# A change to a kernel

A Trainium2 kernel in raw Bass for eight cores. Each change is traced through the code before it is run; then its result is given, and at the end why.

## The inputs

From the reference program:

~~~python
kernel_name = 'mk_seq_postln_d1_jaxref_2048_bd54ba'
def setup_inputs(seed: int = 0):
    np.random.seed(seed)
    _w = jnp.asarray
    def _L0_attn_setup():
        import jax, jax.numpy as jnp
        import numpy as np
        B, T, D = (4, 2048, 2048)
        HS, NH, NG = (128, 16, 4)
        R = NH // NG
        key = jax.random.key(seed)
        ks = jax.random.split(key, 8)
        s = 0.02
        return {'x': jax.random.normal(ks[0], (B, T, D), dtype=jnp.float32), 'WQ': jax.random.normal(ks[1], (HS * NH, D), dtype=jnp.float32) * s, 'bQ': jax.random.normal(ks[2], (HS * NH,), dtype=jnp.float32) * s, 'WK': jax.random.normal(ks[3], (HS * NG, D), dtype=jnp.float32) * s, 'bK': jax.random.normal(ks[4], (HS * NG,), dtype=jnp.float32) * s, 'WV': jax.random.normal(ks[5], (HS * NG, D), dtype=jnp.float32) * s, 'bV': jax.random.normal(ks[6], (HS * NG,), dtype=jnp.float32) * s, 'proj': jax.random.normal(ks[7], (HS * NH, D), dtype=jnp.float32) * s}
    _L0_attn_in = _L0_attn_setup()
    def _L0_ffn_setup():
        import jax, jax.numpy as jnp
        import numpy as np
        HIDDEN = 2048
        INTER = 5632
        B, S = (2, 2048)
        def _ternary(key, shape):
            return jax.random.randint(key, shape, -1, 2).astype(jnp.float32)
        key = jax.random.key(seed)
        ks = jax.random.split(key, 7)
        x = jax.random.normal(ks[0], (B, S, HIDDEN), dtype=jnp.float32)
        gate_w = _ternary(ks[1], (INTER, HIDDEN))
        up_w = _ternary(ks[2], (INTER, HIDDEN))
        down_w = _ternary(ks[3], (HIDDEN, INTER))
        gate_s = jax.random.uniform(ks[4], (INTER,), minval=0.01, maxval=0.1, dtype=jnp.float32)
        up_s = jax.random.uniform(ks[5], (INTER,), minval=0.01, maxval=0.1, dtype=jnp.float32)
        down_s = jax.random.uniform(ks[6], (HIDDEN,), minval=0.01, maxval=0.1, dtype=jnp.float32)
        return {'x': x, 'gate_w': gate_w, 'up_w': up_w, 'down_w': down_w, 'gate_s': gate_s, 'up_s': up_s, 'down_s': down_s}
    _L0_ffn_in = _L0_ffn_setup()
    _d = {
        "L0_attn_x": _L0_attn_in["x"],
        "L0_attn_WQ": _L0_attn_in["WQ"],
        "L0_attn_bQ": _L0_attn_in["bQ"],
        "L0_attn_WK": _L0_attn_in["WK"],
        "L0_attn_bK": _L0_attn_in["bK"],
        "L0_attn_WV": _L0_attn_in["WV"],
        "L0_attn_bV": _L0_attn_in["bV"],
        "L0_attn_proj": _L0_attn_in["proj"],
        "L0_ffn_gate_w": _L0_ffn_in["gate_w"],
        "L0_ffn_up_w": _L0_ffn_in["up_w"],
        "L0_ffn_down_w": _L0_ffn_in["down_w"],
        "L0_ffn_gate_s": _L0_ffn_in["gate_s"],
        "L0_ffn_up_s": _L0_ffn_in["up_s"],
        "L0_ffn_down_s": _L0_ffn_in["down_s"],
    }
    _x0 = _d["L0_attn_x"]
    _d["L0_attn_x"] = jax.random.normal(jax.random.fold_in(jax.random.key(seed), 1), (2, 4096, 2048), dtype=_x0.dtype)
    del _x0
    return _d
~~~

## The kernel

This version passes the check below. Parts that the changes do not touch are left out, as marked.

~~~python
import math
import numpy as np
import ml_dtypes
import concourse.bass as bass
import concourse.mybir as mybir
from concourse.bass_utils import run_bass_kernel_spmd
F32 = mybir.dt.float32
BF16 = mybir.dt.bfloat16
AF = mybir.ActivationFunctionType
OP = mybir.AluOpType
AX = mybir.AxisListType
D = 2048
CT = 16
DQ = 512
T = 4096
NQ = 1024
NT = 8
IT = 44
EPS = 1e-5
RSQ = math.sqrt(128.0)
# ... lines 21 to 23 left out
class Prog:
    def __init__(self, nc):
# ... lines 26 to 29 left out
        self.own = {"tensor": "pe", "vector": "ve", "scalar": "se", "gpsimd": "ge"}
    def sem(self, name):
# ... lines 32 to 35 left out
    def op(self, eng, fn, waits=(), inc=True):
        name = self.sem(self.own[eng]) if inc else None
        self.q[eng].append((fn, [w for w in waits if w is not None], name, 1))
        if not inc:
            return None
        self.cnt[name] += 1
        return (name, self.cnt[name])
    def pe(self, fn, waits=(), inc=False):
        return self.op("tensor", fn, waits, inc)
    def ve(self, fn, waits=(), inc=True):
        return self.op("vector", fn, waits, inc)
    def se(self, fn, waits=(), inc=True):
        return self.op("scalar", fn, waits, inc)
    def dma(self, eng, fn, sem, waits=()):
        name = self.sem(sem)
        self.q[eng].append((fn, [w for w in waits if w is not None], name, 16))
        self.cnt[name] += 16
        return (name, self.cnt[name])
    def wait(self, eng, waits):
        self.q[eng].append((None, [w for w in waits if w is not None], None, 0))
    def emit(self):
        with self.nc.Block() as blk:
            for eng, items in self.q.items():
                def body(e, items=items):
                    seen = {}
                    for fn, waits, name, k in items:
                        for s, v in waits:
                            if seen.get(s, 0) < v:
                                e.wait_ge(self.sems[s], v)
                                seen[s] = v
                        if fn is not None:
                            ins = fn(e)
                            if name is not None:
                                ins.then_inc(self.sems[name], k)
                start = {"sync": blk.sync, "gpsimd": blk.gpsimd, "scalar": blk.scalar,
                                 "tensor": blk.tensor, "vector": blk.vector}[eng]
                start(body)
def build_program():
    nc = bass.Bass("TRN2", target_bir_lowering=False)
    def din(name, shape, dt=F32):
        return nc.dram_tensor(name, shape, dt, kind="ExternalInput").ap()
    xT = din("xT", [NT, 128, CT, 512])
    xq = din("xq", [NT, 128, D])
    wkd = din("wkd", [128, CT, DQ])
    wvd = din("wvd", [128, CT, DQ])
    wqd = din("wqd", [CT, 128, 4, DQ])
    prd = din("prd", [4, 4, 128, 4, 512])
    gud = din("gud", [IT, 128, 2, CT, 128])
    dnd = din("dnd", [4, 11, 128, 4, 512])
    bkd = din("bkd", [128, 4])
    bqd = din("bqd", [128, 4, 4])
    bqr = din("bqr", [4, DQ])
    bvr = din("bvr", [1, DQ])
    gsd = din("gsd", [128, IT])
    usd = din("usd", [128, IT])
    dsd = din("dsd", [1, D])
    mskd = din("mskd", [128, 512], BF16)
    idbd = din("idbd", [128, 128], BF16)
    outd = nc.dram_tensor("outd", [NQ, D], F32, kind="ExternalOutput").ap()
    x1fd = nc.dram_tensor("x1fd", [NQ, D], F32, kind="Internal").ap()
    out_r = outd.rearrange("(q p) o -> q p o", p=128)
    x1f_r = x1fd.rearrange("(q p) o -> q p o", p=128)
# ... lines 98 to 133 stand in the diff
        t = sb(name, shape, dt, o)
        o += -(-math.prod(shape) * size // 32) * 32 / KB
        return t
    gsc = small("gsc", [IT])
    usc = small("usc", [IT])
    bkc = small("bkc", [4])
    bqc = small("bqc", [4])
    bq16 = small("bq16", [4, 4])
    idb = small("idb", [128], BF16, 2)
    mx = small("mx", [2, 8])
    nmx = small("nmx", [NT])
    sm = small("sm", [NT, 2])
    rec = small("rec", [NT])
    st = small("st", [2, 4, 6])
    mv = small("mv", [2, 2])
    ve_ = small("vpe", [2])
    lnv = small("lnv", [2])
    rstd = small("rstd", [2])
    st2 = sb("st2", [NT, 4, 6], F32, 204)
    mv2 = sb("mv2", [NT, 2], F32, 205)
    lv2 = sb("lv2", [NT, 3], F32, 205.25)
    assert o <= 207.8
    bank = [nc.alloc_psum_tensor("pb%d" % i, [128, 512], F32) for i in range(8)]
# ... lines 157 to 419 stand in the diff
            tm = P.pe(lambda e, d=d: e.transpose(
# ... lines 421 to 552 stand in the diff
    t_out = []
    gate_end = [t_h[IT - 1][0], t_h[IT - 1][1]]
    def down(ch):
# ... lines 556 to 569 stand in the diff
        for it in range(cut):
            s = ch * 11 + it // 4
            for tt in range(NT):
                hw = t_h[IT - 5] if it == 0 else (t_h[IT - 1] if it == IT - 4 else [])
                tm = mm(tt, it, [t_dT[s], bf[tt] if it == 0 else None, *hw], it % 4 == 3 and tt == NT - 1)
            if it % 4 == 3:
                t_dT_free[s] = tm
                if s + 8 < 44:
                    load_dT(s + 8, [tm])
        t_st = [None] * NT
        for tt in range(NT):
            for it in range(cut, IT):
                s = ch * 11 + it // 4
                hw = t_h[IT - 1] if it == IT - 4 else []
                tm = mm(tt, it, [t_dT[s], *hw] if it % 4 == 0 else (), it == IT - 1)
            t_st[tt] = bf[tt] = P.ve(lambda e, tt=tt: e.scalar_tensor_tensor(
                out=y2[:, tt, ch * 512:(ch + 1) * 512], in0=bank[tt][:], scalar=1.0,
                in1=dsb[ch % 2][:], op0=OP.mult, op1=OP.mult), [tm, t_ds[ch], *(gate_end if ch == 0 else ())])
            if ch == 3:
                ta = P.ve(lambda e, tt=tt: e.tensor_add(
                    y2[:, tt, ch * 512:(ch + 1) * 512], y2[:, tt, ch * 512:(ch + 1) * 512],
                    x1r[:, tt, :]), [t_st[tt], t_x1r])
                tb = P.ve(lambda e, tt=tt: e.bn_stats(
                    out=st2[:, tt, ch, :], in_=y2[:, tt, ch * 512:(ch + 1) * 512]), [ta])
                t1 = P.ve(lambda e, tt=tt: e.bn_aggr(
                    out=mv2[:, tt, :], in_=st2[:, tt].rearrange("p a s -> p (a s)")), [tb])
                t1 = P.ve(lambda e, tt=tt: e.tensor_scalar(
                    out=lv2[:, tt, 0:1], in0=mv2[:, tt, 1:2], scalar1=float(EPS), scalar2=None,
                    op0=OP.add), [t1])
                t1 = P.se(lambda e, tt=tt: e.activation(
                    out=lv2[:, tt, 1:2], in_=lv2[:, tt, 0:1], func=AF.Ln), [t1])
                t1 = P.se(lambda e, tt=tt: e.activation(
                    out=lv2[:, tt, 2:3], in_=lv2[:, tt, 1:2], func=AF.Exp, scale=-0.5), [t1])
                npart = 4 if tt == NT - 1 else 1
                w = D // npart
                for q in range(npart):
                    tn = P.ve(lambda e, tt=tt, q=q, w=w: e.tensor_scalar(
                        out=y2[:, tt, q * w:(q + 1) * w], in0=y2[:, tt, q * w:(q + 1) * w],
                        scalar1=mv2[:, tt, 0:1], scalar2=lv2[:, tt, 2:3],
                        op0=OP.subtract, op1=OP.mult), [t1])
                    t_out.append(P.dma("sync", lambda e, tt=tt, q=q, w=w: e.dma_start(
                        out=out_r[tt][:, q * w:(q + 1) * w], in_=y2[:, tt, q * w:(q + 1) * w]),
                        "out", [tn]))
        s0 = ch * 11 + cut // 4
        for s in range(s0, ch * 11 + 11):
            t_dT_free[s] = tm
            if s + 8 < 44:
                load_dT(s + 8, [tm])
        if ch < 3:
            for tt in range(NT):
                t_add[tt] = P.ve(lambda e, tt=tt: e.tensor_add(
                    y2[:, tt, ch * 512:(ch + 1) * 512], y2[:, tt, ch * 512:(ch + 1) * 512],
                    x1r[:, tt, :]), [t_st[tt], t_x1r])
                P.ve(lambda e, tt=tt: e.bn_stats(
                    out=st2[:, tt, ch, :], in_=y2[:, tt, ch * 512:(ch + 1) * 512]), [t_add[tt]])
    for ch in range(4):
        down(ch)
    P.wait("sync", [t_out[-1]])
# ... lines 628 to 632 left out
def kernel(L0_attn_x, L0_attn_WQ, L0_attn_bQ, L0_attn_WK, L0_attn_bK,
# ... lines 634 to 642 left out
    wkd = con(WK.reshape(DQ, CT, 128).transpose(2, 1, 0))
    wvd = con(WV.reshape(DQ, CT, 128).transpose(2, 1, 0))
    wqd = con(WQ.reshape(4, DQ, CT, 128).transpose(2, 3, 0, 1))
    prd = con(proj.reshape(4, 4, 128, 4, 512).transpose(1, 3, 2, 0, 4))
    g4 = arr(L0_ffn_gate_w).reshape(IT, 128, CT, 128).transpose(0, 3, 2, 1)
    u4 = arr(L0_ffn_up_w).reshape(IT, 128, CT, 128).transpose(0, 3, 2, 1)
    gud = con(np.stack([g4, u4], axis=2))
    dnd = con(arr(L0_ffn_down_w).reshape(4, 512, 11, 4, 128).transpose(0, 2, 4, 3, 1))
    bQ = arr(L0_attn_bQ)
    shared = dict(
        wkd=wkd, wvd=wvd, wqd=wqd, prd=prd, gud=gud, dnd=dnd,
        bkd=con(arr(L0_attn_bK).reshape(4, 128).T),
        bqd=con(bQ.reshape(4, 4, 128).transpose(2, 1, 0)),
        bqr=con(bQ.reshape(4, DQ)),
        bvr=con(arr(L0_attn_bV).reshape(1, DQ)),
        gsd=con(arr(L0_ffn_gate_s).reshape(IT, 128).T),
        usd=con(arr(L0_ffn_up_s).reshape(IT, 128).T),
        dsd=con(arr(L0_ffn_down_s).reshape(1, D)),
        idbd=np.eye(128, dtype=f32).astype(ml_dtypes.bfloat16))
    in_maps = []
    for c in range(8):
# ... lines 664 to 666 left out
        xb = x[b].reshape(NT, 4, 128, D)[:, tiles].reshape(NT, 512, CT, 128)
# ... lines 668 to 671 left out
        in_maps.append(dict(shared, xT=xTc, xq=con(x[b][own].reshape(NT, 128, D)), mskd=con(m)))
# ... lines 673 to 679 left out
~~~

## The check

Each version is built for the chip and then run in the instruction-level simulator with its race detector on. The run must end, and the outputs must be finite and agree with the reference within bounds. A version can fail by a data race, a semaphore race, a deadlock, NaN or inf, wrong values, a read of memory that it has not written, or a refusal by the build. The simulator fills memory that was never written with NaN and refuses most reads of bytes that still belong to an earlier tile. The race detector takes semaphore waits and drains, with what follows from them, as order. Queue order serves between TensorE's matmuls and transposes, except in the row-tile case below; on another engine it does not order a compute instruction's write after an earlier compute instruction's read, whatever the distance. It also counts as data races, when nothing orders them, two engines on one PSUM bank and 32-partition quadrant, reads included; two matmuls from different row tiles of one tiling mode into one bank and quadrant; and two Pool instructions in which different Q7 cores both read or both write the same 16 partitions, the cores being counted from each operand's start partition. A wait on an engine's compute instruction covers its earlier compute instructions. Most reads of SBUF or PSUM bytes last written under another tensor's name are refused, padding included.

## Change 1, to the kernel above

~~~diff
--- before.py
+++ after.py
@@ -98,36 +98,40 @@
     x1f_c = x1fd.rearrange("(q p) o -> p q o", p=128)
     def sb(name, shape, dt, kb):
         return nc.alloc_sbuf_tensor_at(name, [128] + shape, dt, offset=BASE + int(kb * KB))
-    kT = [sb("kTl", [4, 4, 512], BF16, 152), sb("kTh", [4, 4, 512], BF16, 32)]
-    vv = [sb("vvl", [16, 512], BF16, 168), sb("vvh", [16, 512], BF16, 48)]
-    xown = sb("xown", [CT, 512], BF16, 0)
-    stg = [sb("stg0", [4, 512], F32, 16), sb("stg1", [4, 512], F32, 24)]
-    wk = sb("wk", [CT, DQ], BF16, 64)
-    wv = sb("wv", [CT, DQ], BF16, 80)
-    wqs = sb("wqs", [CT, DQ], BF16, 96)
-    xch = [sb("xch0", [CT, 512], BF16, 112), sb("xch1", [CT, 512], BF16, 128)]
+    KV = [80, 88, 96, 104, 112, 120, 24, 16]
+    kT = [sb("kT%d" % j, [4, 512], BF16, KV[j]) for j in range(NT)]
+    vv = [sb("vv%d" % j, [4, 512], BF16, KV[j] + 4) for j in range(NT)]
+    wk = sb("wk", [CT, DQ], BF16, 0)
+    wv = sb("wv", [CT, DQ], BF16, 64)
+    wqs = sb("wqs", [CT, DQ], BF16, 152)
+    xown = sb("xown", [CT, 512], BF16, 16)
+    xown4 = sb("xown4", [CT, 128], BF16, 192)
+    xch = [sb("xch0", [CT, 512], BF16, 32), sb("xch1", [CT, 512], BF16, 48)]
+    stg = [sb("stg%d" % i, [4, 512], F32, 168 + 8 * i) for i in range(3)]
+    pjs = sb("pjs", [4, D], BF16, 128)
     qT = sb("qT", [4, NQ], BF16, 144)
-    pjs = sb("pjs", [4, D], BF16, 184)
-    NSC = [7, 8]
-    sc = [sb("sc0", [7, 512], F32, 64), sb("sc1", [8, 512], F32, 78)]
-    x1b = [sb("x1b0", [D], BF16, 96), sb("x1b1", [D], BF16, 100)]
-    pt = [sb("pt%d" % i, [4, 128], BF16, 104 + i) for i in range(4)]
-    zn = sb("zn", [512], BF16, 108)
-    zT = [sb("zT0", [4, 128], BF16, 110), sb("zT1", [4, 128], BF16, 111)]
-    pp = [sb("pp0", [7, 512], BF16, 112), sb("pp1", [8, 512], BF16, 119)]
-    y1 = [sb("y10", [D], F32, 128), sb("y11", [D], F32, 136)]
-    x1T = sb("x1T", [CT, NQ], BF16, 0)
+    qn = [sb("qn0", [DQ], BF16, 205), sb("qn1", [DQ], BF16, 196)]
+    LSC = [sb("lsc0", [4, 512], F32, 32), sb("lsc1", [3, 512], F32, 40)]
+    LPP = [sb("lpp0", [4, 512], BF16, 184), sb("lpp1", [3, 512], BF16, 188)]
+    LZN = sb("lzn", [512], BF16, 46)
+    USC = sb("usc_", [8, 512], F32, 152)
+    UPP = sb("upp", [8, 512], BF16, 184)
+    UZN = sb("uzn", [512], BF16, 78)
+    x1b = sb("x1b", [D], BF16, 74)
+    y1 = [sb("y10", [D], F32, 168), sb("y11", [D], F32, 176)]
+    pt = [sb("pt%d" % i, [4, 128], BF16, 192 + i) for i in range(4)]
+    zT = [sb("zT%d" % i, [4, 128], BF16, 196 + i) for i in range(4)]
+    x1T = [sb("x1T0", [CT, 512], BF16, 0), sb("x1T1", [CT, 512], BF16, 16)]
     gu = [sb("gu%d" % i, [2, CT, 128], BF16, 32 + 8 * i) for i in range(4)]
-    hT = sb("hT", [IT, NQ], BF16, 64)
+    hT = [sb("hT0", [IT, 512], BF16, 64), sb("hT1", [IT, 512], BF16, 108)]
     dT = [sb("dT%d" % i, [4, 512], BF16, 152 + 4 * i) for i in range(8)]
-    sil = [sb("sil%d" % i, [512], F32, 184 + 2 * i) for i in range(4)]
+    sil = [sb("sil%d" % i, [512], F32, 200 + 2 * i) for i in range(2)]
     y2 = sb("y2", [NT, D], F32, 0)
     x1r = sb("x1r", [NT, 512], F32, 184)
     dsb = [sb("dsb0", [512], F32, 200), sb("dsb1", [512], F32, 202)]
     bvb = sb("bvb", [DQ], F32, 200)
     bqb = sb("bqb", [DQ], F32, 202)
     msk = sb("msk", [512], BF16, 204)
-    qn = sb("qn", [DQ], BF16, 205)
     o = 206.0
     def small(name, shape, dt=F32, size=4):
         nonlocal o
@@ -157,263 +161,290 @@
     bankb = [b[:].bitcast(BF16) for b in bank]
     P = Prog(nc)
     bf = [None] * 8
+    t_wk, t_wv = [None] * CT, [None] * CT
+    t_x = [[None] * CT for _ in range(NT)]
+    def load_piece(dst, src, lo, hi, sem, table, waits=()):
+        tk = P.dma("gpsimd", lambda e: e.dma_start(out=dst[:, lo:hi, :], in_=src[:, lo:hi, :]),
+                   sem, waits)
+        for ct in range(lo, hi):
+            table[ct] = tk
+    def load_x(j, waits):
+        for p in range(4):
+            load_piece(xch[j % 2], xT[j], 4 * p, 4 * p + 4, "x%d_%d" % (j % 2, p), t_x[j],
+                       waits if p == 0 else ())
+    cuts0 = [0, 1, 2, 4, 6, 8, 10, 12, 14, 16]
+    for p, (lo, hi) in enumerate(zip(cuts0, cuts0[1:])):
+        load_piece(wk, wkd, lo, hi, "wk%d" % p, t_wk)
+        load_piece(xch[0], xT[0], lo, hi, "xa%d" % p, t_x[0])
+        load_piece(wv, wvd, lo, hi, "wv%d" % p, t_wv)
+    load_x(1, [t_x[0][10]])
     t_c = {}
-    for nm, dst, src in (("bkc", bkc[:], bkd), ("bq16", bq16[:], bqd), ("idb", idb[:], idbd),
-                         ("msk", msk[:], mskd), ("gsc", gsc[:], gsd), ("usc", usc[:], usd),
-                         ("bvb", bvb[:], bvr.broadcast_to([128, DQ])),
-                         ("bqr", stg[0][:], bqr.unsqueeze(0).broadcast_to([128, 4, DQ]))):
-        t_c[nm] = P.dma("sync", lambda e, dst=dst, src=src: e.dma_start(out=dst, in_=src), "c_" + nm)
-    t = P.ve(lambda e: e.tensor_reduce(bqc[:], bq16[:], axis=AX.X, op=OP.add), [t_c["bq16"]])
-    t_bqc = t
-    t = P.ve(lambda e: e.tensor_add(stg[0][:, 0:2, :], stg[0][:, 0:2, :], stg[0][:, 2:4, :]),
-             [t_c["bqr"]])
-    t_bqb = P.ve(lambda e: e.tensor_add(bqb[:], stg[0][:, 0, :], stg[0][:, 1, :]), [t])
-    NP = [8] + [4] * 7
-    t_wk, t_wv = [], []
-    t_x = [[None] * CT for _ in range(NT)]
-    def load_x(j, p, waits):
-        n = CT // NP[j]
-        tk = P.dma("gpsimd", lambda e: e.dma_start(
-            out=xch[j % 2][:, p * n:(p + 1) * n, :], in_=xT[j][:, p * n:(p + 1) * n, :]),
-            "x%d_%d" % (j % 2, p), waits)
-        for ct in range(p * n, (p + 1) * n):
-            t_x[j][ct] = tk
-    for p in range(8):
-        s = slice(2 * p, 2 * p + 2)
-        t_wk.append(P.dma("gpsimd", lambda e, s=s: e.dma_start(out=wk[:, s, :], in_=wkd[:, s, :]),
-                          "wk%d" % p))
-        load_x(0, p, ())
-        t_wv.append(P.dma("gpsimd", lambda e, s=s: e.dma_start(out=wv[:, s, :], in_=wvd[:, s, :]),
-                          "wv%d" % p))
-    for p in range(4):
-        load_x(1, p, ())
-    t_stg = [None, t_bqb]
-    t_stg = [t_bqb, None]
-    t_wq, t_pj = [], []
-    nfold = 0
-    def fold(src, dst, gate):
-        nonlocal nfold
-        b = nfold % 2
-        nfold += 1
+    def const(nm, dst, src, waits=()):
+        t_c[nm] = P.dma("sync", lambda e: e.dma_start(out=dst, in_=src), "c_" + nm, waits)
+    const("bkc", bkc[:], bkd)
+    const("bq16", bq16[:], bqd, [t_x[0][4]])
+    for nm, dst, src in (("idb", idb[:], idbd), ("msk", msk[:], mskd), ("gsc", gsc[:], gsd),
+                         ("usc", usc[:], usd), ("bvb", bvb[:], bvr.broadcast_to([128, DQ]))):
+        const(nm, dst, src)
+    const("bqr", stg[0][:], bqr.unsqueeze(0).broadcast_to([128, 4, DQ]), [t_x[1][15]])
+    t_bqc = P.ve(lambda e: e.tensor_reduce(bqc[:], bq16[:], axis=AX.X, op=OP.add), [t_c["bq16"]])
+    t_stg = [None, None, None]
+    t_wq, t_pj = [None] * CT, [None] * 16
+    fold_q = []
+    def stage(src, table, i, dst, b, gate=None):
         tl = P.dma("sync", lambda e: e.dma_start(out=stg[b][:], in_=src), "stg%d" % b,
                    [t_stg[b], gate])
+        fold_q.append((b, tl, table, i, dst))
+    def fold():
+        b, tl, table, i, dst = fold_q.pop(0)
         t1 = P.ve(lambda e: e.tensor_add(stg[b][:, 0:2, :], stg[b][:, 0:2, :], stg[b][:, 2:4, :]),
                   [tl])
-        t2 = P.ve(lambda e: e.tensor_add(dst, stg[b][:, 0, :], stg[b][:, 1, :]), [t1])
-        t_stg[b] = t2
-        return t2
-    def fold_wq(n, gate):
+        t_stg[b] = table[i] = P.ve(
+            lambda e: e.tensor_add(dst, stg[b][:, 0, :], stg[b][:, 1, :]), [t1])
+    n_wq = n_pj = 0
+    def stage_wq(gate=None):
+        nonlocal n_wq
+        i = n_wq
+        n_wq += 1
+        stage(wqd[i], t_wq, i, wqs[:, i, :], (i + 1) % 3, gate)
+    def stage_pj():
+        nonlocal n_pj
+        i = n_pj
+        n_pj += 1
+        g, c = i // 4, i % 4
+        stage(prd[g, c], t_pj, i, pjs[:, g, c * 512:(c + 1) * 512], i % 2)
+    def folds_wq(n):
         for _ in range(n):
-            dt = len(t_wq)
-            t_wq.append(fold(wqd[dt], wqs[:, dt, :], gate))
-    def fold_pj(n):
+            fold()
+            if n_wq < CT:
+                stage_wq()
+    def folds_pj(n):
         for _ in range(n):
-            i = len(t_pj)
-            g, c = i // 4, i % 4
-            t_pj.append(fold(prd[g, c], pjs[:, g, c * 512:(c + 1) * 512], None))
+            fold()
+            if n_pj < 16:
+                stage_pj()
     t_kT = [[None] * 4 for _ in range(NT)]
     t_vv = [None] * 32
-    t_own = [None] * 4
+    t_own = [None] * 5
     t_qT = [None] * NT
     t_kv = [None] * NT
-    def evac_k(j, dq, tm):
-        t_kT[j][dq] = bf[dq] = P.se(lambda e: e.activation(
-            out=kT[j // 4][:, j % 4, dq, :], in_=bank[dq][:], func=AF.Identity,
+    def evac_k(j, dq, bk, tm):
+        t_kT[j][dq] = bf[bk] = P.se(lambda e: e.activation(
+            out=kT[j][:, dq, :], in_=bank[bk][:], func=AF.Identity,
             bias=bkc[:, dq:dq + 1]), [tm, t_c["bkc"]])
-    def evac_v(j, sv, tm):
-        t_vv[j * 4 + sv] = bf[4 + sv] = P.ve(lambda e: e.tensor_add(
-            vv[j // 4][:, (j % 4) * 4 + sv, :], bank[4 + sv][:], bvb[:]), [tm, t_c["bvb"]])
-    def mm_k(j, dq, ct, waits, inc):
+    def evac_v(j, sv, bk, tm):
+        t_vv[j * 4 + sv] = bf[bk] = P.ve(lambda e: e.tensor_add(
+            vv[j][:, sv, :], bank[bk][:], bvb[:]), [tm, t_c["bvb"]])
+    def mm_k(j, dq, ct, bk, waits, inc):
         return P.pe(lambda e: e.matmul(
-            bank[dq][:], wk[:, ct, dq * 128:(dq + 1) * 128], xch[j % 2][:, ct, :],
+            bank[bk][:], wk[:, ct, dq * 128:(dq + 1) * 128], xch[j % 2][:, ct, :],
             start=(ct == 0), stop=(ct == CT - 1)), waits, inc)
-    def mm_v(j, sv, ct, waits, inc):
+    def mm_v(j, sv, ct, bk, waits, inc):
         return P.pe(lambda e: e.matmul(
-            bank[4 + sv][:], xch[j % 2][:, ct, sv * 128:(sv + 1) * 128], wv[:, ct, :],
+            bank[bk][:], xch[j % 2][:, ct, sv * 128:(sv + 1) * 128], wv[:, ct, :],
             start=(ct == 0), stop=(ct == CT - 1)), waits, inc)
+    def k_group(j, dq, bk):
+        for ct in range(CT):
+            tm = mm_k(j, dq, ct, bk, [t_x[j][ct], bf[bk] if ct == 0 else None], ct == CT - 1)
+        evac_k(j, dq, bk, tm)
+    def v_group(j, sv, bk):
+        for ct in range(CT):
+            tm = mm_v(j, sv, ct, bk, [t_wv[ct], bf[bk] if ct == 0 else None], ct == CT - 1)
+        evac_v(j, sv, bk, tm)
+        t_kv[j] = tm
+    def k_outer(j):
+        for ct in range(CT):
+            for dq in range(4):
+                tm = mm_k(j, dq, ct, dq, [t_x[j][ct], bf[dq] if ct == 0 else None], ct == CT - 1)
+                if ct == CT - 1:
+                    evac_k(j, dq, dq, tm)
     def own_copy(j):
-        t_own[j] = P.ve(lambda e: e.tensor_copy(
-            xown[:, :, j * 128:(j + 1) * 128], xch[j % 2][:, :, 0:128]),
-            [t_x[j][ct] for ct in range(CT)])
+        dst = xown[:, :, j * 128:(j + 1) * 128] if j < 4 else xown4[:]
+        t_own[j] = P.ve(lambda e: e.tensor_copy(dst, xch[j % 2][:, :, 0:128]),
+                        [t_x[j][ct] for ct in range(CT)])
     def kv_first():
         for ct in range(CT):
             last = ct == CT - 1
             for dq in range(4):
-                tm = mm_k(0, dq, ct, [t_wk[ct // 2], t_x[0][ct]], last)
+                tm = mm_k(0, dq, ct, dq, [t_wk[ct], t_x[0][ct]], last)
                 if last:
-                    evac_k(0, dq, tm)
+                    evac_k(0, dq, dq, tm)
             for sv in range(4):
-                tm = mm_v(0, sv, ct, [t_wv[ct // 2]], last)
+                tm = mm_v(0, sv, ct, 4 + sv, [t_wv[ct]], last)
                 if last:
-                    evac_v(0, sv, tm)
+                    evac_v(0, sv, 4 + sv, tm)
         t_kv[0] = tm
         own_copy(0)
-    def kv(j, after_first=None):
-        for dq in range(4):
-            for ct in range(CT):
-                tm = mm_k(j, dq, ct, [t_x[j][ct], bf[dq] if ct == 0 else None], ct == CT - 1)
-            evac_k(j, dq, tm)
-            if dq == 0 and after_first is not None:
-                after_first()
-        for s in range(4):
-            for ct in range(CT):
-                tm = mm_v(j, s, ct, [bf[4 + s]] if ct == 0 else (), ct == CT - 1)
-            evac_v(j, s, tm)
-        t_kv[j] = tm
-        if j < 4:
-            own_copy(j)
     def q_batch():
-        for dq in range(4):
-            for ct in range(CT):
+        for ct in range(CT):
+            for dq in range(4):
                 tm = P.pe(lambda e, ct=ct, dq=dq: e.matmul(
                     bank[dq][:], wqs[:, ct, dq * 128:(dq + 1) * 128], xown[:, ct, :],
                     start=(ct == 0), stop=(ct == CT - 1)),
-                    [t_wq[CT - 1], t_own[3], bf[dq]] if ct == 0 else (), ct == CT - 1)
-            tq = bf[dq] = P.se(lambda e, dq=dq: e.activation(
-                out=qT[:, dq, 0:512], in_=bank[dq][:], func=AF.Identity,
-                bias=bqc[:, dq:dq + 1]), [tm, t_bqc])
-        for i in range(4):
-            t_qT[i] = tq
-    t_qn = None
-    def q_tile(i):
-        nonlocal t_qn
+                    [t_wq[ct], t_own[3], bf[dq]] if ct == 0 else [t_wq[ct]], ct == CT - 1)
+                if ct == CT - 1:
+                    t_qT[0] = bf[dq] = P.se(lambda e, dq=dq: e.activation(
+                        out=qT[:, dq, 0:512], in_=bank[dq][:], func=AF.Identity,
+                        bias=bqc[:, dq:dq + 1]), [tm, t_bqc])
+        for i in range(1, 4):
+            t_qT[i] = t_qT[0]
+    t_qn = [None] * NT
+    t_bqb = None
+    def q_tile(i, bk):
+        src = xown4[:] if i == 4 else xch[i % 2][:, :, 0:128]
         for ct in range(CT):
             tm = P.pe(lambda e, ct=ct: e.matmul(
-                bank[4][:], xch[i % 2][:, ct, 0:128], wqs[:, ct, :],
+                bank[bk][:], src[:, ct, :], wqs[:, ct, :],
                 start=(ct == 0), stop=(ct == CT - 1)),
-                [bf[4], t_wq[CT - 1]] if ct == 0 else (), ct == CT - 1)
-        t_kv[i] = tm
-        t_qn = bf[4] = P.ve(lambda e: e.tensor_add(qn[:], bank[4][:], bqb[:]),
-                            [tm, t_bqb, t_qT[i - 1]])
-    def q_turn(i):
+                [bf[bk], t_wq[CT - 1], t_own[4]] if ct == 0 else (), ct == CT - 1)
+        if i > 4:
+            t_kv[i] = tm
+        t_qn[i] = bf[bk] = P.ve(lambda e: e.tensor_add(qn[i % 2][:], bank[bk][:], bqb[:]),
+                                [tm, t_bqb, t_qT[i - 2]])
+    def q_turn(i, bk):
         for dq in range(4):
             tm = P.pe(lambda e, dq=dq: e.transpose(
-                bankb[5][:, dq * 128:(dq + 1) * 128], qn[:, dq * 128:(dq + 1) * 128], idb[:]),
-                [bf[5], t_qn, t_c["idb"]] if dq == 0 else (), dq == 3)
-        t_qT[i] = bf[5] = P.se(lambda e: e.activation(
+                bankb[bk][:, dq * 128:(dq + 1) * 128], qn[i % 2][:, dq * 128:(dq + 1) * 128],
+                idb[:]), [bf[bk], t_qn[i], t_c["idb"]] if dq == 0 else (), dq == 3)
+        t_qT[i] = bf[bk] = P.se(lambda e: e.activation(
             out=qT[:, :, i * 128:(i + 1) * 128],
-            in_=bankb[5][:, 0:512].rearrange("p (d t) -> p d t", d=4), func=AF.Copy), [tm])
+            in_=bankb[bk][:, 0:512].rearrange("p (d t) -> p d t", d=4), func=AF.Copy), [tm])
     kv_first()
-    fold_wq(2, t_kv[0])
-    for j in range(1, NT):
-        if j + 1 < NT:
-            for p in range(4):
-                load_x(j + 1, p, [t_kv[j - 1], t_own[j - 1] if j - 1 < 4 else None])
-        kv(j, (lambda j=j: q_turn(j - 1)) if j >= 5 else None)
+    stage_wq(t_x[1][15])
+    stage_wq()
+    for j in range(1, 7):
+        load_x(j + 1, [t_kv[j - 1], t_own[j - 1] if j - 1 <= 4 else None])
+        if j == 1:
+            k_outer(j)
+        else:
+            for dq in range(4):
+                k_group(j, dq, dq)
+                if j == 6 and dq == 0:
+                    q_turn(5, 6)
+                    q_turn(4, 7)
+        for sv in range(4):
+            v_group(j, sv, 4 + sv)
+        if j <= 4:
+            own_copy(j)
+        if j == 1:
+            t = P.ve(lambda e: e.tensor_add(stg[0][:, 0:2, :], stg[0][:, 0:2, :], stg[0][:, 2:4, :]),
+                     [t_c["bqr"]])
+            t_bqb = t_stg[0] = P.ve(
+                lambda e: e.tensor_add(bqb[:], stg[0][:, 0, :], stg[0][:, 1, :]), [t])
+            stage_wq()
+        if j < 5:
+            folds_wq([0, 3, 4, 4, 5][j])
         if j == 4:
+            stage_pj()
+            stage_pj()
+        if j == 5:
             q_batch()
-        if j >= 4:
-            q_tile(j)
-        if j <= 3:
-            fold_wq([0, 4, 5, 5][j], t_kv[0])
-        else:
-            fold_pj(4)
-    order = [6, 7, 5, 4, 3, 2, 1, 0]
-    S_BANKS, T_BANKS, Z_BANK, PJ_BANKS = [0, 1, 2], [3, 4], 5, [6, 7]
+            q_tile(5, 4)
+            q_tile(4, 5)
+            folds_pj(4)
+        if j == 6:
+            folds_pj(4)
+    order = [3, 2, 1, 0, 7, 6, 5, 4]
+    place = {i: m for m, i in enumerate(order)}
+    S_BANKS, T_BANKS, Z_BANK, PJ_BANKS = [2, 3], [4, 5], 6, [7, 6]
     ns = nt = npj = npt = 0
-    t_sc = [None, None]
-    t_pp = [None, None]
+    t_sc = {}
+    t_pp = {}
+    t_zn_free = None
     t_pt = [None] * 4
-    t_zT = [None, None]
+    t_zT = [None] * 4
+    t_zTr = [None] * NT
     t_exp = [None] * NT
-    t_rec = [None] * NT
+    t_z = [None] * NT
     t_zn = [None] * NT
     t_x1b = [None] * NT
-    t_xb_free = [None, None]
+    t_xb_free = None
     t_st1 = [None] * NT
     t_xq = [None] * NT
     t_x1T = [None] * NT
-    t_z = [None] * NT
-    t_zn_free = None
     t_stat = [None] * NT
-    def load_xq(k):
-        i = order[k]
-        t_xq[i] = P.dma("sync", lambda e: e.dma_start(out=y1[k % 2][:], in_=xq[i]), "xq%d" % (k % 2),
-                        [t_kv[NT - 1], t_st1[order[k - 2]] if k >= 2 else None])
-    def pos(k, c):
-        return NSC[k % 2] - 1 - c
-    def scores(k):
+    t_norm = [None] * NT
+    t_n = [None] * NT
+    def sc_of(i):
+        return (USC, "u") if i > 3 else (LSC[(3 - i) % 2], (3 - i) % 2)
+    def pp_of(i):
+        return (UPP, "u") if i > 3 else (LPP[(3 - i) % 2], (3 - i) % 2)
+    def load_xq(m):
+        i = order[m]
+        t_xq[i] = P.dma("sync", lambda e: e.dma_start(out=y1[m % 2][:], in_=xq[i]), "xq%d" % (m % 2),
+                        [t_st1[order[m - 2]], t_x1b[order[m - 2]]] if m >= 2 else t_stg[0:2])
+    def scores(i):
         nonlocal ns
-        i, b = order[k], k % 2
-        tv = None
+        b = place[i] % 2
+        buf, key = sc_of(i)
         for c in range(i, -1, -1):
-            bk = S_BANKS[ns % 3]
+            bk = S_BANKS[ns % 2]
             ns += 1
             for dq in range(4):
                 tm = P.pe(lambda e, c=c, dq=dq, bk=bk: e.matmul(
-                    bank[bk][:], qT[:, dq, i * 128:(i + 1) * 128], kT[c // 4][:, c % 4, dq, :],
+                    bank[bk][:], qT[:, dq, i * 128:(i + 1) * 128], kT[c][:, dq, :],
                     start=(dq == 0), stop=(dq == 3 and c < i)),
                     [bf[bk], t_qT[i], t_kT[c][3]] if dq == 0 else (), dq == 3 and c < i)
             if c == i:
                 tm = P.pe(lambda e, bk=bk: e.matmul(
                     bank[bk][:], idb[:], msk[:], start=False, stop=True), [t_c["msk"], t_c["idb"]], True)
-            p = pos(k, c)
-            tv = P.ve(lambda e, c=c, p=p, bk=bk: e.tensor_scalar(
-                out=sc[b][:, p, :], in0=bank[bk][:], scalar1=1.0, scalar2=None,
-                op0=OP.mult, op1=OP.max, accum_out=mx[:, b, c:c + 1]), [tm, t_sc[b]])
-            bf[bk] = tv
-        return P.ve(lambda e: e.tensor_reduce(
+            tv = bf[bk] = P.ve(lambda e, c=c, bk=bk: e.tensor_scalar(
+                out=buf[:, i - c, :], in0=bank[bk][:], scalar1=1.0, scalar2=None,
+                op0=OP.mult, op1=OP.max, accum_out=mx[:, b, c:c + 1]), [tm, t_sc.get(key)])
+        tn = P.ve(lambda e: e.tensor_reduce(
             nmx[:, i:i + 1], mx[:, b, 0:i + 1], axis=AX.X, op=OP.max, negate=True), [tv])
-    def softmax(k, t_nm):
-        i, b = order[k], k % 2
-        p0, n = pos(k, i), i + 1
-        cuts = [(p0, p0 + (n + 1) // 2, 0), (p0 + (n + 1) // 2, p0 + n, 1)] if n > 2 else [(p0, p0 + n, 0)]
+        pb, pkey = pp_of(i)
+        n = i + 1
+        cuts = [(0, (n + 1) // 2, 0), ((n + 1) // 2, n, 1)] if n > 2 else [(0, n, 0)]
         te = []
         for lo, hi, h in cuts:
             te.append(P.se(lambda e, lo=lo, hi=hi, h=h: e.activation(
-                out=pp[b][:, lo:hi, :], in_=sc[b][:, lo:hi, :], func=AF.Exp,
-                bias=nmx[:, i:i + 1], scale=1.0, accum_out=sm[:, i, h:h + 1]), [t_nm, t_pp[b]]))
-        t_sc[b] = te[-1]
-        t_exp[i] = [te[0] if p < cuts[0][1] else te[-1] for p in range(NSC[b])]
-        if n > 2:
-            t1 = P.ve(lambda e: e.tensor_scalar(
-                out=rec[:, i:i + 1], in0=sm[:, i, 0:1], scalar1=sm[:, i, 1:2], scalar2=RSQ,
-                op0=OP.add, op1=OP.mult), [te[-1]])
-        else:
-            t1 = P.ve(lambda e: e.tensor_scalar(
-                out=rec[:, i:i + 1], in0=sm[:, i, 0:1], scalar1=RSQ, scalar2=None,
-                op0=OP.mult), [te[-1]])
-        t_rec[i] = P.ve(lambda e: e.reciprocal(rec[:, i:i + 1], rec[:, i:i + 1]), [t1])
-    def turn_p(k, c):
+                out=pb[:, lo:hi, :], in_=buf[:, lo:hi, :], func=AF.Exp,
+                bias=nmx[:, i:i + 1], scale=1.0, accum_out=sm[:, i, h:h + 1]), [tn, t_pp.get(pkey)]))
+        t_sc[key] = te[-1]
+        t_exp[i] = [te[0] if p < cuts[0][1] else te[-1] for p in range(n)]
+    def turn_p(i, c):
         nonlocal nt, npt
-        i, b, p = order[k], k % 2, pos(k, c)
+        pb, pkey = pp_of(i)
         bk = T_BANKS[nt % 2]
         nt += 1
         r = npt % 4
         npt += 1
         for j in range(4):
             tm = P.pe(lambda e, j=j: e.transpose(
-                bankb[bk][:, j * 128:(j + 1) * 128], pp[b][:, p, j * 128:(j + 1) * 128], idb[:]),
-                [bf[bk], t_exp[i][p]] if j == 0 else (), j == 3)
-        t_pp[b] = tm
+                bankb[bk][:, j * 128:(j + 1) * 128], pb[:, i - c, j * 128:(j + 1) * 128], idb[:]),
+                [bf[bk], t_exp[i][i - c]] if j == 0 else (), j == 3)
+        t_pp[pkey] = tm
         tv = bf[bk] = P.se(lambda e: e.activation(
             out=pt[r][:].rearrange("p j t -> p (j t)"), in_=bankb[bk][:, 0:512], func=AF.Copy),
             [tm, t_pt[r]])
         return r, tv
-    def values(k):
-        nonlocal t_zn_free
-        i = order[k]
+    def values(i, hooks=None):
+        hooks = hooks or {}
         cs = list(range(i, -1, -1))
         ready = {}
         for m in range(len(cs) + 2):
             if m < len(cs):
-                ready[m] = turn_p(k, cs[m])
+                ready[m] = turn_p(i, cs[m])
             if m >= 2:
                 c = cs[m - 2]
                 r, tv = ready[m - 2]
                 for j in range(4):
                     first, last = m == 2 and j == 0, m == len(cs) + 1 and j == 3
                     tm = P.pe(lambda e, c=c, r=r, j=j, first=first, last=last: e.matmul(
-                        bank[Z_BANK][:], pt[r][:, j, :], vv[c // 4][:, (c % 4) * 4 + j, :],
+                        bank[Z_BANK][:], pt[r][:, j, :], vv[c][:, j, :],
                         start=first, stop=last),
                         [tv, t_vv[c * 4 + 3], bf[Z_BANK] if first else None] if j == 0 else (), j == 3)
                 t_pt[r] = tm
+            if m in hooks:
+                hooks[m]()
         t_z[i] = tm
+        zn = UZN if i > 3 else LZN
         t_zn[i] = bf[Z_BANK] = P.ve(lambda e: e.tensor_copy(zn[:], bank[Z_BANK][:]),
                                     [tm, t_zn_free])
-    def project(k):
-        nonlocal nt, npj, t_zn_free
-        i, b = order[k], k % 2
+    def turn_z(i):
+        nonlocal nt, t_zn_free
+        zn = UZN if i > 3 else LZN
         bk = T_BANKS[nt % 2]
         nt += 1
         for d in range(4):
@@ -421,132 +452,213 @@
                 bankb[bk][:, d * 128:(d + 1) * 128], zn[:, d * 128:(d + 1) * 128], idb[:]),
                 [bf[bk], t_zn[i]] if d == 0 else (), d == 3)
         t_zn_free = tm
-        tz = bf[bk] = P.ve(lambda e: e.tensor_copy(
-            zT[b][:].rearrange("p d t -> p (d t)"), bankb[bk][:, 0:512]), [tm, t_zT[b]])
+        t_zTr[i] = bf[bk] = P.ve(lambda e: e.tensor_copy(
+            zT[i % 4][:].rearrange("p d t -> p (d t)"), bankb[bk][:, 0:512]), [tm, t_zT[i % 4]])
+    def project(i):
+        nonlocal npj
+        b = place[i] % 2
+        if i > 1:
+            t1 = P.ve(lambda e: e.tensor_scalar(
+                out=rec[:, i:i + 1], in0=sm[:, i, 0:1], scalar1=sm[:, i, 1:2], scalar2=RSQ,
+                op0=OP.add, op1=OP.mult), [t_exp[i][-1]])
+        else:
+            t1 = P.ve(lambda e: e.tensor_scalar(
+                out=rec[:, i:i + 1], in0=sm[:, i, 0:1], scalar1=RSQ, scalar2=None,
+                op0=OP.mult), [t_exp[i][-1]])
+        t_rec = P.ve(lambda e: e.reciprocal(rec[:, i:i + 1], rec[:, i:i + 1]), [t1])
         for c in range(4):
             pb = PJ_BANKS[npj % 2]
             npj += 1
             for d in range(4):
                 tm = P.pe(lambda e, c=c, d=d, pb=pb: e.matmul(
-                    bank[pb][:], zT[b][:, d, :], pjs[:, d, c * 512:(c + 1) * 512],
+                    bank[pb][:], zT[i % 4][:, d, :], pjs[:, d, c * 512:(c + 1) * 512],
                     start=(d == 0), stop=(d == 3)),
-                    [bf[pb], tz, t_pj[15]] if d == 0 else (), d == 3)
+                    [bf[pb], t_zTr[i], t_pj[15]] if d == 0 else (), d == 3)
             ty = bf[pb] = P.ve(lambda e, c=c, pb=pb: e.scalar_tensor_tensor(
                 out=y1[b][:, c * 512:(c + 1) * 512], in0=bank[pb][:], scalar=rec[:, i:i + 1],
                 in1=y1[b][:, c * 512:(c + 1) * 512], op0=OP.mult, op1=OP.add),
-                [tm, t_rec[i], t_xq[i]])
+                [tm, t_rec, t_xq[i]])
             ts = P.ve(lambda e, c=c: e.bn_stats(out=st[:, b, c, :], in_=y1[b][:, c * 512:(c + 1) * 512]),
                       [ty])
-        t_zT[b] = tm
-        t_stat[i] = ts
-    def norm1(k):
-        i, b = order[k], k % 2
-        ts = t_stat[i]
+        t_zT[i % 4] = tm
         t1 = P.ve(lambda e: e.bn_aggr(out=mv[:, b, :], in_=st[:, b].rearrange("p a s -> p (a s)")), [ts])
-        t1 = P.ve(lambda e: e.tensor_scalar(
+        t_stat[i] = P.ve(lambda e: e.tensor_scalar(
             out=ve_[:, b:b + 1], in0=mv[:, b, 1:2], scalar1=float(EPS), scalar2=None, op0=OP.add), [t1])
-        t1 = P.se(lambda e: e.activation(out=lnv[:, b:b + 1], in_=ve_[:, b:b + 1], func=AF.Ln), [t1])
+    def norm_a(i):
+        b = place[i] % 2
+        t1 = P.se(lambda e: e.activation(out=lnv[:, b:b + 1], in_=ve_[:, b:b + 1], func=AF.Ln), [t_stat[i]])
         t1 = P.se(lambda e: e.activation(out=rstd[:, b:b + 1], in_=lnv[:, b:b + 1], func=AF.Exp,
                                          scale=-0.5), [t1])
-        tn = P.ve(lambda e: e.tensor_scalar(
+        t_n[i] = P.ve(lambda e: e.tensor_scalar(
             out=y1[b][:], in0=y1[b][:], scalar1=mv[:, b, 0:1], scalar2=rstd[:, b:b + 1],
             op0=OP.subtract, op1=OP.mult), [t1])
-        t_x1b[i] = P.se(lambda e: e.activation(out=x1b[b][:], in_=y1[b][:], func=AF.Copy),
-                        [tn, t_xb_free[b]])
-        ts = P.dma("sync", lambda e: e.dma_start(out=x1f_r[i], in_=y1[b][:]), "x1f%d" % b, [tn])
-        t_st1[i] = ts
-        if k + 2 < NT:
-            P.wait("sync", [t_x1b[i]])
-            load_xq(k + 2)
-    def turn_x1(k):
-        nonlocal nt
-        i, b = order[k], k % 2
+        t_st1[i] = P.dma("sync", lambda e: e.dma_start(out=x1f_r[i], in_=y1[b][:]), "x1f%d" % b, [t_n[i]])
+    def norm_b(i):
+        m, b = place[i], place[i] % 2
+        t_x1b[i] = P.se(lambda e: e.activation(out=x1b[:], in_=y1[b][:], func=AF.Copy),
+                        [t_n[i], t_xb_free])
+        if m + 2 < NT:
+            load_xq(m + 2)
+    def turn_x1(i):
+        nonlocal nt, t_xb_free
         for h in range(2):
             bk = T_BANKS[nt % 2]
             nt += 1
             for d in range(8):
                 tm = P.pe(lambda e, d=d, h=h, bk=bk: e.transpose(
                     bankb[bk][:, d * 128:(d + 1) * 128],
-                    x1b[b][:, (h * 8 + d) * 128:(h * 8 + d + 1) * 128], idb[:]),
+                    x1b[:, (h * 8 + d) * 128:(h * 8 + d + 1) * 128], idb[:]),
                     [bf[bk], t_x1b[i]] if d == 0 else (), d == 7)
-            eng = P.se if h == 0 else P.ve
             src = bankb[bk].rearrange("p (d t) -> p d t", d=8)
-            dst = x1T[:, h * 8:h * 8 + 8, i * 128:(i + 1) * 128]
-            gate = t_pj[15] if h == 0 else None
+            dst = x1T[i // 4][:, h * 8:h * 8 + 8, (i % 4) * 128:(i % 4 + 1) * 128]
             if h == 0:
                 ta = bf[bk] = P.se(lambda e, dst=dst, src=src: e.activation(
-                    out=dst, in_=src, func=AF.Copy), [tm, t_pj[15]])
+                    out=dst, in_=src, func=AF.Copy), [tm])
             else:
                 tb = bf[bk] = P.ve(lambda e, dst=dst, src=src: e.tensor_copy(dst, src), [tm])
-        t_xb_free[b] = tm
+        t_xb_free = tm
         t_x1T[i] = [ta, tb]
-    t_gu = [None] * IT
+    t_gu = [[None, None] for _ in range(IT)]
     t_gu_free = [None] * 4
-    t_sil = [None] * 4
+    gu_at = {}
+    ngu = 0
+    t_sil = [None] * 2
     t_h = [[None, None] for _ in range(IT)]
     nu = 0
-    def load_gu(it, waits):
-        t_gu[it] = P.dma("gpsimd", lambda e: e.dma_start(out=gu[it % 4][:], in_=gud[it]),
-                         "gu%d" % (it % 4), list(waits) + [t_gu_free[it % 4]])
-    def unit(it, tch, gb, ub, more=()):
+    def load_gu(it, waits=()):
+        nonlocal ngu
+        s = ngu % 4
+        ngu += 1
+        gu_at[it] = (s, P.dma("gpsimd", lambda e: e.dma_start(out=gu[s][:], in_=gud[it]),
+                              "gu%d" % s, list(waits) + [t_gu_free[s]]))
+    def half(it, tch, w, bk, more=()):
+        s, tg = gu_at[it]
+        xw = [t for i in range(4 * tch, 4 * tch + 4) for t in t_x1T[i]]
+        for ct in range(CT):
+            tm = P.pe(lambda e, ct=ct: e.matmul(
+                bank[bk][:], gu[s][:, w, ct, :], x1T[tch][:, ct, :],
+                start=(ct == 0), stop=(ct == CT - 1)),
+                [tg, bf[bk]] + xw if ct == 0 else (), ct == CT - 1)
+        t_gu_free[s] = tm
+        return tm
+    def unit(it, tch, gb, ub, more=(), between=None):
         nonlocal nu
-        s = nu % 4
+        s = nu % 2
         nu += 1
-        xw = [w for i in range(4 * tch, 4 * tch + 4) for w in t_x1T[i]]
-        for w, bk in ((0, gb), (1, ub)):
-            for ct in range(CT):
-                tm = P.pe(lambda e, w=w, bk=bk, ct=ct: e.matmul(
-                    bank[bk][:], gu[it % 4][:, w, ct, :], x1T[:, ct, tch * 512:(tch + 1) * 512],
-                    start=(ct == 0), stop=(ct == CT - 1)),
-                    [t_gu[it], bf[bk]] + xw if ct == 0 else (), ct == CT - 1)
-            if w == 0:
-                ta = bf[gb] = P.se(lambda e: e.activation(
-                    out=sil[s][:], in_=bank[gb][:], func=AF.Silu, scale=gsc[:, it:it + 1]),
-                    [tm, t_sil[s], t_c["gsc"], *more])
-        t_gu_free[it % 4] = tm
+        tm = half(it, tch, 0, gb)
+        ta = bf[gb] = P.se(lambda e: e.activation(
+            out=sil[s][:], in_=bank[gb][:], func=AF.Silu, scale=gsc[:, it:it + 1]),
+            [tm, t_sil[s], t_c["gsc"], *more])
+        if between is not None:
+            between()
+        tm = half(it, tch, 1, ub)
         t_h[it][tch] = bf[ub] = t_sil[s] = P.ve(lambda e: e.scalar_tensor_tensor(
-            out=hT[:, it, tch * 512:(tch + 1) * 512], in0=bank[ub][:], scalar=usc[:, it:it + 1],
+            out=hT[tch][:, it, :], in0=bank[ub][:], scalar=usc[:, it:it + 1],
             in1=sil[s][:], op0=OP.mult, op1=OP.mult), [tm, ta, t_c["usc"], *more])
-    q_turn(7)
+    q_tile(6, 7)
+    k_group(7, 0, 0)
+    folds_pj(1)
+    q_turn(6, 5)
+    scores(3)
+    k_group(7, 1, 1)
+    folds_pj(1)
+    k_group(7, 2, 0)
+    values(3)
+    folds_pj(1)
+    scores(2)
+    turn_z(3)
+    k_group(7, 3, 1)
+    folds_pj(1)
+    q_tile(7, 7)
+    values(2)
+    scores(1)
+    turn_z(2)
+    q_turn(7, 5)
+    v_group(7, 0, 0)
+    folds_pj(1)
+    values(1)
+    scores(0)
+    turn_z(1)
+    v_group(7, 1, 1)
+    folds_pj(1)
+    v_group(7, 2, 0)
+    folds_pj(1)
+    values(0)
+    v_group(7, 3, 1)
+    folds_pj(1)
+    turn_z(0)
     load_xq(0)
     load_xq(1)
-    t_nm = {}
-    for k in range(NT + 3):
-        if k < NT:
-            t_nm[k] = scores(k)
-        if 2 <= k < NT + 2:
-            project(k - 2)
-        if 1 <= k < NT + 1:
-            values(k - 1)
-        if k < NT:
-            softmax(k, t_nm[k])
-        if 2 <= k < NT + 2:
-            norm1(k - 2)
-        if 3 <= k:
-            turn_x1(k - 3)
-        if k == 4:
-            for it in range(4):
-                load_gu(it, [t_z[4]])
-    att_end = [w for i in range(NT) for w in t_x1T[i]] + [t_st1[order[-1]], t_st1[order[-2]]]
+    FIRST = 6
+    for it in range(4):
+        load_gu(it, [t_z[0], t_zn_free, t_kv[7]] if it == 0 else ())
+    u_more = [t_vv[31], t_qn[7]]
+    scores(7)
+    project(3)
+    values(7, {4: lambda: norm_a(3), 7: lambda: norm_b(3)})
+    project(2)
+    scores(6)
+    turn_x1(3)
+    turn_z(7)
+    values(6, {3: lambda: norm_a(2), 6: lambda: norm_b(2)})
+    project(1)
+    scores(5)
+    turn_x1(2)
+    turn_z(6)
+    values(5, {3: lambda: norm_a(1), 5: lambda: norm_b(1)})
+    project(0)
+    scores(4)
+    turn_x1(1)
+    turn_z(5)
+    values(4, {3: lambda: norm_a(0), 5: lambda: norm_b(0)})
+    project(7)
+    turn_x1(0)
+    turn_z(4)
+    unit(0, 0, 0, 1, u_more, lambda: (norm_a(7), norm_b(7)))
+    load_gu(4)
+    project(6)
+    unit(1, 0, 0, 1, u_more, lambda: (norm_a(6),))
+    load_gu(5)
+    turn_x1(7)
+    norm_b(6)
+    project(5)
+    unit(2, 0, 0, 1, u_more, lambda: (norm_a(5),))
+    turn_x1(6)
+    norm_b(5)
+    project(4)
+    unit(3, 0, 0, 1, u_more, lambda: (norm_a(4),))
+    turn_x1(5)
+    norm_b(4)
+    unit(4, 0, 0, 1, u_more)
+    unit(5, 0, 0, 1, u_more)
+    turn_x1(4)
+    att_end = [w for i in range(NT) for w in t_x1T[i]] + [t_st1[4], t_st1[5]]
     ring = [0, 1, 2, 3, 4, 5, 6, 7]
     nr = 0
-    seq = [(it, 1) for it in range(4)] + [(it, 0) for it in range(4)]
-    seq += [(it, h) for it in range(4, IT) for h in (1, 0)]
+    seq = [(2, 1), (3, 1), (4, 1), (5, 1)]
+    again = [0, 1]
+    for it in range(FIRST, IT):
+        seq += [(it, 1), (it, 0)]
+        if it in (12, 20):
+            seq.append(((it - 12) // 8, 1))
+    loads = [s[0] for n, s in enumerate(seq) if n >= 4 and s[1] == 1]
     t_dT = [None] * 44
     t_dT_free = [None] * 44
     def load_dT(s, waits):
         t_dT[s] = P.dma("gpsimd", lambda e: e.dma_start(out=dT[s % 8][:], in_=dnd[s // 11, s % 11]),
                         "dT%d" % (s % 8), waits)
-    first = True
+    left = {}
     for it, h in seq:
-        unit(it, h, ring[nr % 8], ring[(nr + 1) % 8], att_end if first else ())
-        first = False
+        left[it] = left.get(it, 0) + 1
+    for n, (it, h) in enumerate(seq):
+        unit(it, h, ring[nr % 8], ring[(nr + 1) % 8], att_end if n == 0 else ())
         nr += 2
-        if h == 0 and it + 4 < IT:
-            load_gu(it + 4, ())
+        left[it] -= 1
+        if left[it] == 0 and loads:
+            load_gu(loads.pop(0))
         if (it, h) == (16, 0):
             for s in range(8):
-                load_dT(s, [t_z[0]])
+                load_dT(s, att_end)
     t_ds = [None] * 4
     t_add = [None] * NT
     t_x1r = None
@@ -556,14 +668,14 @@
         nonlocal t_x1r
         t_ds[ch] = P.dma("sync", lambda e, ch=ch: e.dma_start(
             out=dsb[ch % 2][:], in_=dsd[:, ch * 512:(ch + 1) * 512].broadcast_to([128, 512])),
-            "ds%d" % (ch % 2), att_end + [t_add[NT - 1]] if ch >= 2 else att_end)
+            "ds%d" % (ch % 2), [t_add[NT - 1]] if ch >= 2 else gate_end)
         t_x1r = P.dma("sync", lambda e, ch=ch: e.dma_start(
             out=x1r[:], in_=x1f_c[:, :, ch * 512:(ch + 1) * 512]), "x1r",
             [t_st1[i] for i in range(NT)] + (gate_end if ch == 0 else [t_add[NT - 1]]))
         def mm(tt, it, waits, inc):
             s = ch * 11 + it // 4
             return P.pe(lambda e: e.matmul(
-                bank[tt][:], hT[:, it, tt * 128:(tt + 1) * 128], dT[s % 8][:, it % 4, :],
+                bank[tt][:], hT[tt // 4][:, it, (tt % 4) * 128:(tt % 4 + 1) * 128], dT[s % 8][:, it % 4, :],
                 start=(it == 0), stop=(it == IT - 1)), waits, inc)
         cut = 40 if ch < 3 else 12
         tm = None
~~~

### Trace

1. Hunks in order.
(a) Memory map: kT/vv become eight per-chunk tiles (`KV = [80,...,120,24,16]`). New are xown4 (192), a third stg, qn as a pair (205, 196), LSC/LPP/LZN, USC/UPP/UZN, a single x1b (74), four zT (196-200). x1T and hT are split in halves; sil drops to 2 slots at 200.
(b) Loads: nine pieces each of wk/x/wv, new sems "wk%d", "xa%d", "wv%d", a fold queue over 3 stg slots.
(c) K/V and Q: bank parameters, k_outer, q_tile(i, bk).
(d) Attention: order 3,2,1,0,7,6,5,4; S banks 2,3, T 4,5, Z 6, PJ 7,6; norm split into norm_a/norm_b; softmax inside scores.
(e) FFN: gu slots by ngu, units 0-5 of half 0 interleaved, seq reloads it 0 and 1.
(f) down: dsb gate becomes gate_end; hT is indexed by half.

2. Do the new tiles fit where placed? hT0 is 44*512*2 bytes = 44 KiB, 64-108; hT1 108-152. USC is 16 KiB, 152-168; UPP 8 KiB, 184-192; LSC1 6 KiB, 40-46, then LZN 46-47. x1b 74-78, UZN 78-79. zT ends at 200. Nothing passes a neighbour that is live at the same time, subject to the steps below.

3. Fold queue. The bqr constant fills stg[0]. `(i + 1) % 3` sends i=0 to slot 1, i=1 to slot 2. After chunk 1, bqb is built, t_stg[0] is set and i=2 goes to slot 0. folds_wq then pops slots 1,2,0 and restages 3,4,5 in those slots. The counts 3+4+4+5 give 16 folds; 3 + 13 stages give 16. The last pops find an exact queue. For proj, two stages at j=4, then folds 4+4+8 = 16, so t_pj[15] exists before project(3). Each stage waits for t_stg[b], the VE read of that slot.

4. xch reuse. load_x(6) at j=5 overwrites xch[0], yet Q of tile 4 is still to come. It reads xown4, and the load waits for t_kv[4] and t_own[4]. load_x(7) overwrites xch[1] after t_kv[5], which `if i > 4: t_kv[i] = tm` moved to q_tile(5). Only p == 0 carries waits, but the gpsimd sequencer blocks there before issuing p = 1..3.

5. kT[6]/vv[6] (24-32) and kT[7]/vv[7] (16-24) lie on xown. xown is read last by q_batch at j=5. evac_k(6) waits for a later PE ticket, which covers those reads, and PE had waited for t_own[3]. Ordered.

6. LSC0/LSC1/LZN lie on xch[0], last read by q_tile(6). scores(3) writes after its own later PE ticket. LPP lies on stg[2]: exp waits tn on VE, after every wq fold. pt lies on xown4, read by q_tile(4) long before. zT[0] lies on qn[1]: q_turn(7) reads it, and turn_z(0)'s VE copy waits for a later transpose. USC lies on wqs, whose last reader is q_tile(7), ahead of scores(7). All are ordered, through PE or, for LPP, through VE.

7. Same-engine write after read on VE: mx. scores(1) reuses mx[:,0]; its VE write waits `t_sc.get(key)` = exp(3), which waited tn(3). scores(7) has no "u" ticket yet. Its tm comes after values(1) on PE, which waited exp(1), which waited tn(1). That chain orders it. scores(6) waits exp(7); PE again covers mx[:,1]'s earlier readers.

8. st, mv, ve_, lnv and rstd by parity. project(1) writes st[:,0] after ty, which waits t_xq[1]. That load waits t_st1[3], which waits t_n[3], which read rstd and mv. So bn_aggr(3) is covered too. load_xq also waits t_x1b, which replaces the removed sync wait.

9. Single x1b. norm_b(2) in values(6) follows turn_x1(3); norm_b(1) follows turn_x1(2); norm_b(7) in unit(0) follows turn_x1(0); norm_b(6) follows turn_x1(7). t_xb_free is current each time. Its first write lands on wv after project(3), itself after v_group(7,3).
The loads precede use as well: tile 5 (m=6) is loaded in norm_b(7), before project(5); tile 4 in norm_b(6), before project(4).

10. zn and zT. values(7) writes UZN after turn_z(0); turn_z(7) runs before values(6). turn_z(7) waits t_zT[3] from project(3), and likewise 6/2, 5/1 and 4/0, each project printed earlier. values hooks 4,7 / 3,6 / 3,5 / 3,5 are within len+2 trips (10, 9, 8, 7).

11. PSUM. Bank 6 serves values and project, bank 7 q_tile and project, banks 0,1 the tail K/V and early units. Every first matmul waits bf[bk]. No project is emitted inside a values group, so no second start clears bank 6's open sum. A case such as q_turn(6, 5) against turn_p takes bf[5] from its SE copy.

12. First gu loads overwrite 32-64 (LSC, LZN, xch[1]). They wait t_z[0], t_zn_free and t_kv[7]. t_z[0] follows SE's exp(0) through turn_p, hence all lower exps; t_zn_free is turn_z(0)'s read of LZN; t_kv[7] ends at v_group(7,3). Later loads sit behind on that queue.

13. Early units. x1T0 is complete at turn_x1(0), before unit(0). hT0 for it 0-5 writes 64-70, only over wv, clear of x1b at 74. sil lies on bvb/bqb: u_more waits t_vv[31] and t_qn[7], the last VE readers. x1T1 (16-32) is written first by turn_x1(7), after scores/values of 7 and 6.

14. gu ring. Loads 0-3 take slots 0-3, 4 and 5 take 0 and 1. (2,1) finishes and 6 takes slot 2; (3,1) gives 7 slot 3; (4,1) gives 8 slot 0; (5,1) gives 9 slot 1. A middle trip: it=12, then (0,1), then 13. loads lists 12, 0, 13 in the same order, so FIFO slots agree and gu_at[0] is rebound after unit(0,0,...). The last load is 43. Every t_h pair is filled.

15. Ending. dT (152-184) waits att_end, with t_st1[4] and t_st1[5] for both y1 slots and t_x1T[4] after the last exp. dsb lies on sil; gate_end is the last VE read of sil. y2 on x1T/gu follows PE tickets. hT[tt // 4] with `(tt % 4) * 128` matches the old column.

16. Deadlock: every wait names a ticket issued earlier in one emission order, so no queue cycle can arise. None tickets: t_qT[4..7], t_kT[7][3], t_xq and t_zTr are all set before use. wk/wv/xa add distinct semaphores, below the 256 on the core, of which some are reserved.

17. Weighing: no place stayed open. The riskiest new access is the gu load over LSC, LZN and xch[1]; `[t_z[0], t_zn_free, t_kv[7]]` closes it. Next is mx at scores(7), closed by the chain in step 7. Small residue: the host code left out, which the diff does not touch. The forecast is a pass.

Verdict before the run: it passes the check (chance of passing: 89 in 100).

### Result

The version passed the check. It also gave the right result on a Trainium2 chip.

## Why change 1 passed

A near version failed with a data race:

~~~text
RaceCondition: Single-core race (core 0)
WRITE(sil0_108) without proper synchronization with prior op WRITE(dsb0_112) that updates ds0 to 16, but this WRITE only waited on ds0 >= 0. The prior op is SDMA packets on HWDGE queue of SP (qSPDynamicHW) engines 0,1,2,3,4,5,6,7,8,9,10,11,12,13,14,15 (#56 on engine 0).
Prior Instruction I-252 :  SP DMACopy out=[dt.float32@dsb0_112_set:[[512, 128], [1, 512]]] in=[dt.float32@dsd_set:[[0, 128], [1, 512]]] queue=qSPDynamicHW mode=Copy oob_is_err=True cce_op=AluOpType.bypass single_packet=False ant_dge_precooked=True  update:S[ds0]+=16
[cut]
~~~

From that version to this one:

~~~diff
--- before.py
+++ after.py
@@ -669,5 +669,5 @@
         t_ds[ch] = P.dma("sync", lambda e, ch=ch: e.dma_start(
             out=dsb[ch % 2][:], in_=dsd[:, ch * 512:(ch + 1) * 512].broadcast_to([128, 512])),
-            "ds%d" % (ch % 2), att_end + [t_add[NT - 1]] if ch >= 2 else att_end)
+            "ds%d" % (ch % 2), [t_add[NT - 1]] if ch >= 2 else gate_end)
         t_x1r = P.dma("sync", lambda e, ch=ch: e.dma_start(
             out=x1r[:], in_=x1f_c[:, :, ch * 512:(ch + 1) * 512]), "x1r",
~~~

The tightest reuse is at 200 to 204 KiB. `sil` shrinks to two slots at `200 + 2 * i`, exactly where `dsb0` (200) and `dsb1` (202) stand. Each `sil` slot is 512 floats, 2 KiB, so sil0 equals dsb0 in bytes.

In the kernel before the change `sil` stood at 184 to 192. There the wait on `att_end` was enough for the `dsb` load, because no gate-up unit used those bytes.

Now units write `sil` until the last of `seq`. The line that holds is `[t_add[NT - 1]] if ch >= 2 else gate_end`. `gate_end` is `t_h[IT - 1][0]` and `t_h[IT - 1][1]`, the VectorE instructions that read `sil` last. A wait on an engine's compute instruction covers its earlier compute instructions, so all reads and, through their waits, all ScalarE writes of `sil` are done.

The near version kept `att_end`. The SP queue could issue I-252 once attention ended, while SiLU results still went to those bytes. The message names that pair: WRITE(sil0_108) against the write of dsb0_112, with `ds0 >= 0` as the only wait. dsb1 overlaps sil1 in the same way, but its load stands on the sync queue behind the `x1r` load of `ch == 0`, which waits for `gate_end`, so that load was ordered even in the near version.

The rule comes from the check: no wait, no order between the DMA and ScalarE.

The trace in hindsight. The forecast was right. Step 15 decided it: "dsb lies on sil; gate_end is the last VE read of sil" names the very overlap that failed in the near version, though step 17 ranked other places higher. Two phrases are false. Step 1 (b) calls "wk%d" and "wv%d" new semaphores, and step 16 counts them as added, but the old code already used eight of each; of the wk/wv/xa names only `wk8`, `wv8` and the nine "xa%d" are new, and the total stays small. The other is in step 11, "Every first matmul waits bf[bk]"; `kv_first` passes only `[t_wk[ct], t_x[0][ct]]` and `[t_wv[ct]]`, harmless since `bf` is still None there. The other counts recount correctly: 16 folds, hook trips of 10, 9, 8 and 7. Step 17's doubt over unprinted host code is settled by the correct results in the check and on the chip.

To carry over. When a memory map is repacked so that a buffer lands on bytes used by a later phase's load, recheck that load's gate: it must wait for the last reader of the new occupant, since the old gate may have covered only the former one.
